# A change to a kernel

A Trainium2 kernel in Tile for eight cores. Each change is traced through the code before it is run; then its result is given, and at the end why.

## The inputs

From the reference program:

~~~python
kernel_name = 'mk_decoder_postln_d1_seqx_r4_f066ce'
~~~

The reference program's inputs, by name, type and shape, before any split over the cores:

~~~text
x: bfloat16 [8, 512, 256]
ctx_1024: bfloat16 [8, 512, 256]
L0_attn_Wq: bfloat16 [256, 256]
L0_attn_bq: bfloat16 [256]
L0_attn_Wk: bfloat16 [256, 256]
L0_attn_bk: bfloat16 [256]
L0_attn_Wv: bfloat16 [256, 256]
L0_attn_bv: bfloat16 [256]
L0_attn_Wp: bfloat16 [256, 256]
L0_attn_bp: bfloat16 [256]
L0_xattn_W_Q: bfloat16 [16, 256, 64]
L0_xattn_W_K: bfloat16 [16, 256, 64]
L0_xattn_W_V: bfloat16 [16, 256, 64]
L0_xattn_W_O: bfloat16 [16, 64, 256]
L0_xattn_b_Q: bfloat16 [16, 64]
L0_xattn_b_K: bfloat16 [16, 64]
L0_xattn_b_V: bfloat16 [16, 64]
L0_xattn_b_O: bfloat16 [256]
L0_ffn_Wg: bfloat16 [8, 256]
L0_ffn_W1: bfloat16 [8, 512, 256]
L0_ffn_b1: bfloat16 [8, 512]
L0_ffn_W2: bfloat16 [8, 512, 256]
L0_ffn_b2: bfloat16 [8, 512]
L0_ffn_W3: bfloat16 [8, 256, 512]
L0_ffn_b3: bfloat16 [8, 256]
~~~

## The kernel

This version passes the check below.

~~~python
import concourse.bass as bass
import concourse.tile as tile
from concourse import mybir
BF = mybir.dt.bfloat16
F32 = mybir.dt.float32
I32 = mybir.dt.int32
I16 = mybir.dt.int16
ALU = mybir.AluOpType
ACT = mybir.ActivationFunctionType
AX = mybir.AxisListType
ET = mybir.EngineType
ALL8 = ("core_a", "core_b", "hbm")
RG = [list(range(8))]
MAGIC = 1.5 * 2.0**20
def input_shard_spec():
    return {
        "x": (ALL8, None, None),
        "ctx_1024": (ALL8, None, None),
        "L0_xattn_W_Q": (ALL8, None, None),
        "L0_xattn_W_K": (ALL8, None, None),
        "L0_xattn_W_V": (ALL8, None, None),
        "L0_ffn_W1": (ALL8, None, None),
        "L0_ffn_W2": (ALL8, None, None),
        "L0_ffn_W3": (ALL8, None, None),
    }
def kernel(tc, ins, outs):
    nc = tc.nc
    with (
        tc.sbuf_pool(name="cst", bufs=1) as cst,
        tc.sbuf_pool(name="wk", bufs=2) as wk,
        tc.psum_pool(name="pp", bufs=2) as pp,
        tc.manual_schedule(engines={ET.PE, ET.Activation, ET.DVE, ET.Pool}),
    ):
        body(tc, nc, ins, outs[0], cst, wk, pp)
def body(tc, nc, ins, out, cst, wk, pp):
    V, S, G, T = nc.vector, nc.scalar, nc.gpsimd, nc.tensor
    def big(name, shape=(128, 2, 512), dt=F32):
        return pp.tile(list(shape), dt, name=name, tag="big", bufs=2)
    def mm(name, shape=(128, 512), dt=F32):
        return pp.tile(list(shape), dt, name=name, tag="mm", bufs=2)
    def zb(name, shape=(128, 512), dt=F32):
        return pp.tile(list(shape), dt, name=name, tag="z", bufs=2)
    def tmpf(name, shape=(128, 512), dt=F32):
        return wk.tile(list(shape), dt, name=name, tag="tmpf", bufs=4)
    ident = cst.tile([128, 128], BF, name="ident")
    G.memset(ident[:], 0.0)
    G.affine_select(out=ident[:], in_=ident[:], compare_op=ALU.not_equal, fill=1.0, base=0,
                    pattern=[[-1, 128]], channel_multiplier=1)
    wqkv_sh = cst.tile([128, 3, 2, 2, 64], BF, name="wqkv_sh")
    x_nat = cst.tile([128, 4, 256], BF, name="x_nat", tag="x_nat")
    ctx_nat = cst.tile([128, 4, 256], BF, name="ctx_nat")
    wa = cst.tile([128, 2, 4, 256], BF, name="wa", tag="wa")
    w12n = cst.tile([128, 2, 4, 256], BF, name="w12n", tag="acc")
    w3n = cst.tile([128, 2, 512], BF, name="w3n")
    wo = cst.tile([128, 8, 256], BF, name="wo")
    bfree = cst.tile([1, 4, 256], BF, name="bfree")
    brow = cst.tile([82, 128], BF, name="brow")
    bkn = cst.tile([8, 128], BF, name="bkn")
    wgn = cst.tile([8, 256], BF, name="wgn")
    b3n = cst.tile([8, 256], BF, name="b3n")
    def ldw(q, i, n):
        q.dma_start(out=wqkv_sh[:, i], in_=ins[f"L0_xattn_W_{n}"].rearrange("h (ko p) d -> p h ko d", p=128))
    def lda(q, i, n):
        q.dma_start(out=wa[:, :, i, :], in_=ins[f"L0_attn_W{n}"].rearrange("(o p) d -> p o d", p=128))
    nc.sync.dma_start(out=x_nat[:], in_=ins["x"][0].rearrange("(o p) d -> p o d", p=128))
    S.preload_act_table_set("exp_and_others")
    ldw(nc.sync, 0, "K")
    ldw(nc.sync, 1, "V")
    lda(nc.scalar, 0, "k")
    ldw(nc.scalar, 2, "Q")
    lda(nc.sync, 1, "v")
    nc.sync.dma_start(out=ctx_nat[:], in_=ins["ctx_1024"][0].rearrange("(o p) d -> p o d", p=128))
    lda(nc.sync, 2, "q")
    nc.scalar.dma_start(out=bkn[:], in_=ins["L0_xattn_b_K"].rearrange("(j a) d -> j (a d)", a=2))
    lda(nc.sync, 3, "p")
    for i in range(2):
        nc.sync.dma_start(out=w12n[:, i], in_=ins[f"L0_ffn_W{i + 1}"][0].rearrange("(o p) h -> p o h", p=128))
    nc.sync.dma_start(out=w3n[:], in_=ins["L0_ffn_W3"][0].rearrange("(o p) f -> p o f", p=128))
    wz = cst.tile([128, 512], BF, name="wz")
    V.memset(wz[:], 0.0)
    ones = cst.tile([1, 128], BF, name="ones")
    V.memset(ones[:], 1.0)
    mhalf = cst.tile([128, 4], F32, name="mhalf")
    V.memset(mhalf[:], -0.5)
    def fill(ap, n):
        for i in range(n):
            T.matmul(ap, lhsT=wz[:, 0:128], rhs=wz[:], start=True, stop=True)
    def tpose(dst, blocks, cp, ps):
        for i, b in enumerate(blocks):
            T.transpose(ps[:, i, :], b, ident[:])
        cp(dst, ps[:, :len(blocks), :])
    def tp8(name, alloc):
        return alloc(name, (128, 8, 128), BF)
    vcopy = lambda o, i: V.tensor_copy(o, i)
    scopy = lambda o, i: S.copy(o, i)
    w8 = cst.tile([128, 3, 2, 2, 64], BF, name="w8")
    wall = cst.tile([128, 8, 768], BF, name="wall", tag="wall")
    c8 = cst.tile([128, 4, 256], BF, name="c8")
    bdmask = cst.tile([128, 128], F32, name="bdmask")
    kv_ps = []
    with tc.collective(replica_groups=RG, shared_outs=[wall[:]], sems=1, stream="a") as cc:
        G.dma_start(out=bfree[:, 0, :], in_=ins["L0_attn_bk"][:].unsqueeze(0))
        G.dma_start(out=bfree[:, 1, :], in_=ins["L0_attn_bv"][:].unsqueeze(0))
        G.dma_start(out=brow[80:82, :], in_=ins["L0_attn_bq"].rearrange("(o p) -> o p", p=128))
        G.dma_start(out=bfree[:, 2, :], in_=ins["L0_attn_bp"][:].unsqueeze(0))
        G.dma_start(out=brow[64:72, :], in_=ins["L0_xattn_b_Q"].rearrange("(j a) d -> j (a d)", a=2))
        G.dma_start(out=brow[72:80, :], in_=ins["L0_xattn_b_V"].rearrange("(j a) d -> j (a d)", a=2))
        G.dma_start(out=brow[0:32, :], in_=ins["L0_ffn_b1"].rearrange("e (o p) -> (e o) p", p=128))
        G.dma_start(out=brow[32:64, :], in_=ins["L0_ffn_b2"].rearrange("e (o p) -> (e o) p", p=128))
        G.memset(bdmask[:], 1.0)
        G.affine_select(out=bdmask[:], in_=bdmask[:], compare_op=ALU.is_ge, fill=0.0, base=0,
                        pattern=[[-16, 8], [0, 16]], channel_multiplier=1)
        G.affine_select(out=bdmask[:], in_=bdmask[:], compare_op=ALU.is_ge, fill=0.0, base=15,
                        pattern=[[16, 8], [0, 16]], channel_multiplier=-1)
        e8 = tmpf("r8e", (128, 3, 256), BF)
        t8 = wk.tile([128, 1024], F32, name="r8t", bufs=1)
        for w in range(3):
            src = wqkv_sh[:, w].rearrange("p h k d -> p (h k d)")
            t = t8[:, w * 256:(w + 1) * 256]
            V.tensor_scalar(e8[:, w].bitcast(I16), src.bitcast(I16), 0x7F80, None, op0=ALU.bitwise_and)
            V.tensor_scalar(e8[:, w], e8[:, w], 2.0**-6, MAGIC, op0=ALU.max, op1=ALU.mult)
            V.tensor_tensor(t, src, e8[:, w], op=ALU.add)
            V.tensor_tensor(w8[:, w].rearrange("p k h d -> p h k d"), t.rearrange("p (h k d) -> p h k d", h=2, k=2),
                            e8[:, w].rearrange("p (h k d) -> p h k d", h=2, k=2), op=ALU.subtract)
        inc = cc.remote_dma_broadcast_einops(wall[:], w8[:].rearrange("p w k h d -> p (w k h d)"), remote_sem=cc.sems[0], repeat="R p f -> S p R f")
        G.memset(wo[:, 0, 0:1], 0.0)
        nc.sync.dma_start(out=wo[:], in_=ins["L0_xattn_W_O"].rearrange("h d m -> (h d) m").rearrange("(o p) m -> p o m", p=128))
        cc.wait_inc(cc.sems[0], inc, acquire=[wall[:]])
    wallv = wall[:].rearrange("p r (w k c) -> p r w k c", w=3, k=2)
    wt = cst.tile([128, 24, 128], BF, name="wt")
    wmoe = cst.tile([128, 8, 24, 128], BF, name="wmoe")
    xT = cst.tile([128, 2, 4, 128], BF, name="xT", tag="xT")
    pre = big("pre")
    kvps = [(zb("kps0", (128, 2, 256)), big("vps0", (128, 2, 256))), (zb("kps1", (128, 2, 256)), big("vps1", (128, 2, 256)))]
    fill(pre[:, 0, :], 5)
    for tg in range(2):
        tpose(xT[:, :, tg * 2:tg * 2 + 2, :], [x_nat[:, to, o * 128:(o + 1) * 128] for o in range(2) for to in (2 * tg, 2 * tg + 1)],
              lambda d, p: S.copy(d, p.rearrange("p (a b) c -> p a b c", a=2)), mm("xtp", (128, 4, 128), BF))
    xTv = xT[:].rearrange("p a b c -> p a (b c)")
    fill(pre[:, 0, :], 2)
    kvn = cst.tile([128, 4, 2, 256], BF, name="kvn", tag="kvn")
    bcol = cst.tile([128, 90], F32, name="bcol")
    for tg in range(2):
        pk, pv_ = kvps[tg]
        for w, pb in ((0, pk), (1, pv_)):
            for i in range(2):
                to = tg * 2 + i
                for o in range(2):
                    T.matmul(pb[:, i, :], lhsT=xT[:, o, to, :], rhs=wa[:, o, w, :], start=(o == 0), stop=False)
                T.matmul(pb[:, i, :], lhsT=ones[:], rhs=bfree[:, w, :], start=False, stop=True)
        ek = tmpf("ek", (128, 2, 256))
        S.activation(ek[:], pk[:], ACT.Exp)
        rk = tmpf("rk", (128, 2, 256))
        S.activation(rk[:], pk[:], ACT.Relu)
        S.copy(kvn[:, tg * 2:tg * 2 + 2, 1, :], pv_[:])
        V.scalar_tensor_tensor(kvn[:, tg * 2:tg * 2 + 2, 0, :], in0=ek[:], scalar=1.0, in1=rk[:], op0=ALU.min, op1=ALU.add)
        if tg == 0:
            csrc = ctx_nat[:].rearrange("p a b -> p (a b)")
            ec = wk.tile([128, 1024], BF, name="r8c", bufs=1)
            V.tensor_scalar(ec[:].bitcast(I16), csrc.bitcast(I16), 0x7F80, None, op0=ALU.bitwise_and)
            V.tensor_scalar(ec[:], ec[:], 2.0**-6, MAGIC, op0=ALU.max, op1=ALU.mult)
            G.tensor_tensor(t8[:], csrc, ec[:], op=ALU.add)
            G.tensor_tensor(c8[:].rearrange("p a b -> p (a b)"), t8[:], ec[:], op=ALU.subtract)
            G.dma_start(out=wgn[:], in_=ins["L0_ffn_Wg"][:])
            G.dma_start(out=b3n[:], in_=ins["L0_ffn_b3"][:])
            G.dma_start(out=bfree[:, 3, :], in_=ins["L0_xattn_b_O"][:].unsqueeze(0))
    bps = zb("bps", (128, 90), BF)
    T.transpose(bps[:, 0:82], brow[:], ident[:82, :82])
    T.transpose(bps[:, 82:90], bkn[:], ident[:8, :8])
    V.tensor_copy(bcol[:], bps[:])
    qT1 = cst.tile([128, 2, 512], BF, name="qT1")
    qe = []
    for m in range(2):
        ps = mm("qps")
        for o in range(2):
            T.matmul(ps[:], lhsT=wa[:, o, 2, m * 128:(m + 1) * 128], rhs=xTv[:, o, :], start=(o == 0), stop=(o == 1))
        qe.append((tmpf("eq"), tmpf("rq"), ps))
    S.activation(qe[0][0][:], qe[0][2][:], ACT.Exp, bias=bcol[:, 80:81])
    V.tensor_scalar(qe[0][1][:], qe[0][2][:], bcol[:, 80:81], 0.0, op0=ALU.add, op1=ALU.max)
    S.activation(qe[1][1][:], qe[1][2][:], ACT.Relu, bias=bcol[:, 81:82])
    S.activation(qe[1][0][:], qe[1][2][:], ACT.Exp, bias=bcol[:, 81:82])
    kvbd = cst.tile([128, 2, 128], BF, name="kvbd")
    for m in range(2):
        ps = big("bdps", (128, 128))
        for to in range(4):
            T.matmul(ps[:], lhsT=kvn[:, to, 0, m * 128:(m + 1) * 128], rhs=kvn[:, to, 1, m * 128:(m + 1) * 128], start=(to == 0), stop=(to == 3))
        V.tensor_tensor(kvbd[:, m, :], ps[:], bdmask[:], op=ALU.mult)
    def q1(h):
        for m in range(2):
            t = slice(h * 256, h * 256 + 256)
            V.scalar_tensor_tensor(qT1[:, m, t], in0=qe[m][0][:, t], scalar=1.0, in1=qe[m][1][:, t], op0=ALU.min, op1=ALU.add)
    q1(0)
    x1 = cst.tile([128, 4, 256], F32, name="x1")
    x8 = cst.tile([128, 4, 256], BF, name="x8")
    x8T = [cst.tile([128, 2, 2, 128], BF, name=f"x8T{h}") for h in range(2)]
    a1s = []
    oT1 = cst.tile([128, 2, 2, 256], BF, name="oT1")
    def init(h):
        ps = zb("a1ps", (128, 2, 256))
        a1s.append(ps)
        T.matmul(ps[:], lhsT=ones[:], rhs=bfree[:, 2:3, :].to_broadcast([1, 2, 256]), start=True, stop=False)
        for i in range(2):
            T.matmul(ps[:, i, :], lhsT=ident[:], rhs=x_nat[:, h * 2 + i, :], start=False, stop=False)
    c8T = cst.tile([128, 2, 512], BF, name="c8T")
    kT = cst.tile([128, 8, 512], BF, name="kT")
    vv = cst.tile([128, 4, 16, 65], BF, name="vv")
    G.memset(vv[:, :, :, 64:65], 1.0)
    def kproj(j):
        ps = mm("kps")
        for o in range(2):
            T.matmul(ps[:], lhsT=wallv[:, j, 0, o, :], rhs=c8T[:, o, :], start=(o == 0), stop=(o == 1))
        S.activation(kT[:, j, :], ps[:], ACT.Identity, bias=bcol[:, 82 + j:83 + j])
    def vproj(to, g, cp):
        ps = mm("vps")
        for o in range(2):
            T.matmul(ps[:], lhsT=c8T[:, o, to * 128:(to + 1) * 128], rhs=wallv[:, 4 * g:4 * g + 4, 1, o, :], start=(o == 0), stop=(o == 1))
        cp(vv[:, to, 8 * g:8 * g + 8, 0:64], ps[:].rearrange("p (b c) -> p b c", c=64))
    def ln_bn(srcs):
        sts = []
        for s in srcs:
            st = wk.tile([128, 6], F32, name="lnst", bufs=4)
            V.bn_stats(out=st[:], in_=s)
            sts.append(st)
        return sts
    def ln_agg(sts, mv=None, rs=None):
        n = len(sts)
        if mv is None:
            mv = wk.tile([128, n, 2], F32, name="lnmv", bufs=3)
            rs = wk.tile([128, n], F32, name="lnrs", bufs=3)
        for i, st in enumerate(sts):
            V.bn_aggr(out=mv[:, i, :], in_=st[:])
        V.tensor_scalar(rs[:], mv[:, :, 1], 1e-5, None, op0=ALU.add)
        G.tensor_tensor(rs[:], rs[:], mhalf[:, :n], op=ALU.pow)
        return mv, rs
    def ln_stats(srcs, mv=None, rs=None):
        return ln_agg(ln_bn(srcs), mv, rs)
    def ln_apply(dst, s, st, i):
        V.tensor_scalar(dst, s, st[0][:, i, 0:1], st[1][:, i:i + 1], op0=ALU.subtract, op1=ALU.mult)
    def ln1a(h):
        return ln_bn([a1s[h][:, i, :] for i in range(2)])
    def ln1b(h, st, engines):
        e = tmpf("x8e", (128, 2, 256))
        t = tmpf("x8t", (128, 2, 256))
        for i in range(2):
            to = h * 2 + i
            ln_apply(x1[:, to, :], a1s[h][:, i, :], st, i)
            yield
            V.tensor_scalar(e[:, i].bitcast(I32), x1[:, to, :].bitcast(I32), 0x7F800000, None, op0=ALU.bitwise_and)
            V.tensor_scalar(e[:, i], e[:, i], 2.0**-6, MAGIC, op0=ALU.max, op1=ALU.mult)
            yield
        for i, E in enumerate(engines):
            E.tensor_tensor(t[:, i], x1[:, h * 2 + i, :], e[:, i], op=ALU.add)
            E.tensor_tensor(x8[:, h * 2 + i, :], t[:, i], e[:, i], op=ALU.subtract)
            yield
    def x8tr(h, cp=None):
        tpose(x8T[h][:].rearrange("p a b c -> p (a b) c"), [x8[:, h * 2 + i, o * 128:(o + 1) * 128] for o in range(2) for i in range(2)],
              cp or vcopy, mm("x8p", (128, 4, 128), BF))
    def wtr(i, cp):
        if i < 2:
            blocks = [w12n[:, i, fo, ho * 128:(ho + 1) * 128] for ho in range(2) for fo in range(4)]
        else:
            blocks = [w3n[:, ho, fo * 128:(fo + 1) * 128] for fo in range(4) for ho in range(2)]
        tpose(wt[:, i * 8:i * 8 + 8, :], blocks, cp, tp8("wtp", big))
    def o1(h):
        po = [mm("o1ps", (128, 256)) for m in range(2)]
        for m in range(2):
            T.matmul(po[m][:], lhsT=kvbd[:, m, :], rhs=qT1[:, m, h * 256:(h + 1) * 256], start=True, stop=True)
        S.copy(oT1[:, h, 0, :], po[0][:])
        S.copy(oT1[:, h, 1, :], po[1][:])
    def a1(h):
        for i in range(2):
            for m in range(2):
                T.matmul(a1s[h][:, i, :], lhsT=oT1[:, h, m, i * 128:(i + 1) * 128], rhs=wa[:, m, 3, :], start=False, stop=(m == 1 and i == 1))
    init(0)
    o1(0)
    q1(1)
    wtr(0, scopy)
    a1(0)
    sts = ln1a(0)
    init(1)
    o1(1)
    st0 = ln_agg(sts)
    ps = tp8("ctp", big)
    for i, (o, to) in enumerate((o, to) for o in range(2) for to in range(4)):
        T.transpose(ps[:, i, :], c8[:, to, o * 128:(o + 1) * 128], ident[:])
    S.copy(c8T[:].rearrange("p a (b c) -> p (a b) c", c=128), ps[:])
    a1(1)
    for _ in ln1b(0, st0, (G, V)):
        pass
    kproj(0)
    kproj(1)
    wtr(1, scopy)
    vproj(0, 0, scopy)
    x8tr(0)
    wtr(2, scopy)
    qT = [cst.tile([128, 8, 256], BF, name=f"qT{h}") for h in range(2)]
    zT = [cst.tile([128, 8, 2, 128], BF, name=f"zT{h}", tag=("kvn", "zT1")[h]) for h in range(2)]
    pTs = {}
    OFF = {0: 0, 1: 256, 2: 512, 3: 768}
    def qproj(h, j, onact=False):
        ps = mm("qxps", (128, 256))
        for o in range(2):
            T.matmul(ps[:], lhsT=wallv[:, j, 2, o, :], rhs=x8T[h][:, o], start=(o == 0), stop=(o == 1))
        if onact:
            S.activation(qT[h][:, j, :], ps[:], ACT.Identity, bias=bcol[:, 64 + j:65 + j])
        else:
            V.tensor_scalar(qT[h][:, j, :], ps[:], bcol[:, 64 + j:65 + j], None, op0=ALU.add)
    def score(h, j, g):
        if g == h * 0:
            pTs[h, j] = wk.tile([128, 2, 384 + 512 * h], BF, name="pT", tag=f"pT{h}", bufs=4 - h)
        pT = pTs[h, j]
        diag = g == h
        n = 384 if diag else 512
        lo = g * 512
        ps = big("sps")
        for b in range(2):
            kt = g * 2 + b
            q0 = 128 if diag and b else 0
            for hh in range(2):
                T.matmul(ps[:, hh, b * 256:b * 256 + 256 - q0], lhsT=kT[64 * hh:64 * hh + 64, j, kt * 128:kt * 128 + 128],
                         rhs=qT[h][64 * hh:64 * hh + 64, j, q0:256], start=True, stop=True)
        S.activation(pT[:, :, lo:lo + n], ps[:, :, :n], ACT.Exp, scale=0.125)
        if diag:
            blk = pT[:, :, lo:lo + n].rearrange("p h (b c) -> p h b c", c=128)[:, :, 0::2, :]
            G.affine_select(out=blk, in_=blk, compare_op=ALU.is_ge, fill=0.0, base=0, pattern=[[0, 2], [0, 2], [1, 128]], channel_multiplier=-1)
    zn = [cst.tile([128, 2, 1024], BF, name=f"zn{h}", tag=("wa", "zn1")[h]) for h in range(2)]
    rall = cst.tile([128, 2, 8, 4, 1], F32, name="rall")
    def pv(h, j):
        pT = pTs[h, j]
        zps = zb("zps", (128, 2, 2, 65))
        for qt in range(2):
            for hh in range(2):
                for kt in range(2 * h + qt + 1):
                    o = OFF[kt] + (qt * 128 if kt != 2 * h + 1 else 0)
                    T.matmul(zps[:, qt, hh, :], lhsT=pT[:, hh, o:o + 128], rhs=vv[:, kt, 2 * j + hh, :],
                             start=(kt == 0), stop=(kt == 2 * h + qt))
        zf = zps[:].rearrange("p a b c -> p (a b) c")
        V.reciprocal(rall[:, h, j], zf[:, :, 64:65])
        V.tensor_tensor(zn[h][:, :, j * 128:(j + 1) * 128].rearrange("p a (b c) -> p a b c", c=64), zps[:, :, :, 0:64],
                        rall[:, h, j].rearrange("p (a b) c -> p a b c", a=2).to_broadcast([128, 2, 2, 64]), op=ALU.mult)
    def ztr(h, jp):
        ps = zb("ztp", (128, 2, 2, 128), BF)
        for p in range(2):
            j = 2 * jp + p
            for qt in range(2):
                T.transpose(ps[:, p, qt, :], zn[h][:, qt, j * 128:(j + 1) * 128], ident[:])
        for p in range(2):
            j = 2 * jp + p
            V.tensor_scalar(zT[h][:, j], ps[:, p], bcol[:, 72 + j:73 + j], None, op0=ALU.add)
    x2b = cst.tile([128, 4, 256], BF, name="x2b")
    x2T = [cst.tile([128, 2, 2, 128], BF, name=f"x2T{h}") for h in range(2)]
    acc = cst.tile([128, 4, 256], F32, name="acc", tag="acc")
    comb = cst.tile([128, 4, 8], F32, name="comb")
    lst = [cst.tile([1, 10], I32, name=f"lst{h}") for h in range(2)]
    use = [cst.tile([1, 9], I32, name=f"use{h}") for h in range(2)]
    dsc = cst.tile([1, 8], F32, name="dsc")
    G.iota(dsc[:], pattern=[[1, 8]], base=2**23, channel_multiplier=0, allow_small_or_imprecise_dtypes=True)
    n16 = cst.tile([128, 1], BF, name="n16")
    G.memset(n16[:], 16.0)
    wgT = cst.tile([128, 2, 8], BF, name="wgT")
    def consts():
        gps = mm("gps", (128, 2, 8), BF)
        for o in range(2):
            T.transpose(gps[:, o, :], wgn[:, o * 128:(o + 1) * 128], ident[:8, :8])
        V.tensor_copy(wgT[:], gps[:])
    def keep(name, shape, dt=F32):
        return [cst.tile(shape, dt, name=f"{name}{h}") for h in range(2)]
    res = [cst.tile([128, 2, 256], F32, name=f"res{h}", tag=("xT", "x_nat")[h]) for h in range(2)]
    res_mv, res_rs = keep("rmv", [128, 2, 2]), keep("rrs", [128, 2])
    lgs, m8s, ges, d8s = (keep(n, [128, 2, 8]) for n in ("lg", "m8", "ge", "d8"))
    acts, cbs, cTs = keep("act", [128, 9], BF), keep("cb", [128, 2, 8], BF), keep("cT", [8, 2, 128], BF)
    def guard():
        mx = wk.tile([128, 2], F32, name="gmx", bufs=1)
        bits = rall[:].rearrange("p h a b c -> p (h a b c)").bitcast(I32)
        V.tensor_reduce(out=mx[:, 0:1], in_=bits, op=ALU.max, axis=AX.X)
        V.tensor_reduce(out=mx[:, 1:2], in_=bits, op=ALU.min, axis=AX.X)
        V.tensor_scalar(mx[:, 0:1], mx[:, 0:1], float(0x69045951), None, op0=ALU.is_ge)
        V.scalar_tensor_tensor(acts[1][:, 8:9], in0=mx[:, 1:2], scalar=float(0x0DA24260), in1=mx[:, 0:1], op0=ALU.is_lt, op1=ALU.max)
    def safe(h):
        with tc.For_i(0, 8, iteration_sync="reg_based") as j:
            for qt in range(2):
                q0 = h * 256 + qt * 128
                zr = zb("zr", (128, 2, 64))
                zs = wk.tile([128, 2, 64], BF, name="zs", bufs=1)
                for hh in range(2):
                    P = slice(64 * hh, 64 * hh + 64)
                    ps = mm("srow")
                    qz = wk.tile([128, 128], BF, name="qz", bufs=1)
                    V.memset(qz[:], 0.0)
                    V.tensor_copy(qz[P, :], qT[h][P, bass.ds(j, 1), qt * 128:qt * 128 + 128].rearrange("p a b -> p (a b)"))
                    T.matmul(ps[:], lhsT=qz[:], rhs=kT[:, bass.ds(j, 1), :].rearrange("p a b -> p (a b)"), start=True, stop=True)
                    sc = tmpf("sc")
                    V.tensor_scalar(sc[:], ps[:], 0.125, None, op0=ALU.mult)
                    G.affine_select(out=sc[:], in_=sc[:], compare_op=ALU.is_ge, fill=-1000.0, base=q0, pattern=[[-1, 512]], channel_multiplier=1)
                    nm = wk.tile([128, 2], F32, name="nm", bufs=1)
                    V.tensor_reduce(out=nm[:, 0:1], in_=sc[:], op=ALU.max, axis=AX.X)
                    V.tensor_scalar(nm[:, 0:1], nm[:, 0:1], -1.0, None, op0=ALU.mult)
                    S.activation(sc[:], sc[:], ACT.Exp, bias=nm[:, 0:1], accum_out=nm[:, 1:2])
                    V.reciprocal(nm[:, 1:2], nm[:, 1:2])
                    pn = wk.tile([128, 512], BF, name="pn", bufs=1)
                    V.tensor_scalar(pn[:], sc[:], nm[:, 1:2], None, op0=ALU.mult)
                    pt = mm("ptp", (128, 4, 128), BF)
                    for kt in range(4):
                        T.transpose(pt[:, kt, :], pn[:, kt * 128:(kt + 1) * 128], ident[:])
                    ptn = wk.tile([128, 4, 128], BF, name="ptn", bufs=1)
                    V.tensor_copy(ptn[:], pt[:])
                    for kt in range(4):
                        T.matmul(zr[:, hh, :], lhsT=ptn[:, kt, :], rhs=vv[:, kt, bass.ds(j * 2 + hh, 1), 0:64].rearrange("p a b -> p (a b)"), start=(kt == 0), stop=(kt == 3))
                V.tensor_copy(zs[:], zr[:])
                zt = mm("ztr", (128, 128), BF)
                T.transpose(zt[:], zs[:].rearrange("p a b -> p (a b)"), ident[:])
                V.tensor_scalar(zT[h][:, bass.ds(j, 1), qt, :].rearrange("p a b -> p (a b)"), zt[:], bv8[:, bass.ds(j, 1)], None, op0=ALU.add)
        with tc.For_i(0, 1, iteration_sync="reg_based"):
            g = post(h)
            for _ in range(13):
                next(g)
        with tc.For_i(0, 8, iteration_sync="reg_based") as e:
            stage((h, e), None)
            last(h, e)
    V.memset(acts[0][:], 0.0)
    def post(h):
        sl = slice(h * 2, h * 2 + 2)
        pb = mm("ops", (128, 2, 256))
        r, lg, m8, ge, d8, act, cb, cT = (t[h] for t in (res, lgs, m8s, ges, d8s, acts, cbs, cTs))
        for i in range(2):
            for j in range(8):
                T.matmul(pb[:, i, :], lhsT=zT[h][:, j, i, :], rhs=wo[:, j, :], start=(j == 0), stop=False)
                if j == 3 or (j == 7 and i == 0):
                    if j == 7:
                        T.matmul(pb[:, i, :], lhsT=ones[:], rhs=bfree[:, 3, :], start=False, stop=True)
                    yield
        T.matmul(pb[:, 1, :], lhsT=ones[:], rhs=bfree[:, 3, :], start=False, stop=True)
        V.tensor_tensor(r[:], pb[:], x1[:, sl, :], op=ALU.add)
        st = ln_stats([r[:, i, :] for i in range(2)], res_mv[h], res_rs[h])
        yield
        for i in range(2):
            ln_apply(x2b[:, h * 2 + i, :], r[:, i, :], st, i)
        yield
        tpose(x2T[h][:].rearrange("p a b c -> p (a b) c"), [x2b[:, h * 2 + i, o * 128:(o + 1) * 128] for o in range(2) for i in range(2)],
              scopy, mm("x2p", (128, 4, 128), BF))
        yield
        ps = mm("gps2", (128, 2, 8))
        for i in range(2):
            for o in range(2):
                T.matmul(ps[:, i, :], lhsT=x2T[h][:, o, i, :], rhs=wgT[:, o, :], start=(o == 0), stop=(o == 1))
        V.tensor_copy(lg[:], ps[:])
        for i in range(2):
            V.max(out=m8[:, i, :], in_=lg[:, i, :])
        V.tensor_tensor(ge[:], lg[:], m8[:, :, 1:2].to_broadcast([128, 2, 8]), op=ALU.is_ge)
        V.tensor_tensor(act[:, 0:8], ge[:, 0, :], ge[:, 1, :], op=ALU.max)
        yield
        cnt = mm("cnt", (1, 9))
        T.matmul(cnt[:], lhsT=n16[:], rhs=act[:], start=True, stop=True)
        key = wk.tile([1, 8], F32, name="key", bufs=1)
        k8 = wk.tile([1, 8], F32, name="k8", bufs=1)
        V.scalar_tensor_tensor(key[:], in0=cnt[:, 0:8], scalar=16.0, in1=dsc[:], op0=ALU.min, op1=ALU.add)
        V.max(out=k8[:], in_=key[:])
        V.tensor_scalar(lst[h][:, 0:8], k8[:].bitcast(I32), 7, None, op0=ALU.bitwise_and)
        V.tensor_scalar(use[h][:, 0:8], k8[:].bitcast(I32), 16, None, op0=ALU.bitwise_and)
        V.tensor_scalar(use[h][:, 8:9], cnt[:, 8:9], 0.0, 16.0, op0=ALU.add, op1=ALU.min)
        yield
        nact = wk.tile([1, 2], F32, name="nact", bufs=1)
        wgt = wk.tile([1, 9], F32, name="wgt", bufs=1)
        cum = wk.tile([1, 8], F32, name="cum", bufs=1)
        num = wk.tile([1, 8], F32, name="num", bufs=1)
        G.memset(wgt[:, 8:9], 0.0)
        G.tensor_copy(wgt[:, 0:8], use[h][:, 0:8])
        G.tensor_copy(cum[:], use[h][:, 0:8])
        G.tensor_copy(num[:], lst[h][:, 0:8])
        G.memset(wgt[:, 0:3], 16.0)
        G.tensor_tensor(wgt[:, 0:8], wgt[:, 0:8], wgt[:, 1:9], op=ALU.subtract)
        G.tensor_tensor(num[:], wgt[:, 0:8], num[:], op=ALU.mult)
        G.tensor_tensor(cum[:, 0:4], cum[:, 0:4], cum[:, 4:8], op=ALU.add)
        G.tensor_tensor(cum[:, 0:2], cum[:, 0:2], cum[:, 2:4], op=ALU.add)
        G.tensor_tensor(nact[:, 0:1], cum[:, 0:1], cum[:, 1:2], op=ALU.add)
        G.tensor_tensor(num[:, 0:4], num[:, 0:4], num[:, 4:8], op=ALU.add)
        G.tensor_tensor(num[:, 0:2], num[:, 0:2], num[:, 2:4], op=ALU.add)
        G.tensor_tensor(nact[:, 1:2], num[:, 0:1], num[:, 1:2], op=ALU.add)
        G.tensor_scalar(lst[h][:, 8:10], nact[:], 1 / 16, None, op0=ALU.mult)
        yield
        md = wk.tile([128, 2, 1], F32, name="md", bufs=1)
        V.tensor_tensor(md[:], m8[:, :, 0:1], m8[:, :, 1:2], op=ALU.add)
        V.scalar_tensor_tensor(d8[:], in0=md[:].to_broadcast([128, 2, 8]), scalar=-0.5, in1=lg[:], op0=ALU.mult, op1=ALU.add)
        S.activation(d8[:], d8[:], ACT.Tanh)
        yield
        V.tensor_scalar(d8[:], d8[:], 0.5, 0.5, op0=ALU.mult, op1=ALU.add)
        V.tensor_tensor(comb[:, sl, :], d8[:], ge[:], op=ALU.mult)
        V.tensor_copy(cb[:], comb[:, sl, :])
        yield
        cps2 = mm("cps2", (8, 2, 128), BF)
        for i in range(2):
            T.transpose(cps2[:, i, :], cb[:, i, :], ident[:])
        V.tensor_copy(cT[:], cps2[:])
        yield
        bp3 = mm("bps3", (128, 2, 256))
        for i in range(2):
            T.matmul(bp3[:, i, :], lhsT=cT[:, i, :], rhs=b3n[:], start=True, stop=True)
        for i in range(2):
            V.scalar_tensor_tensor(acc[:, h * 2 + i, :], in0=r[:, i, :], scalar=st[1][:, i:i + 1], in1=bp3[:, i, :], op0=ALU.mult, op1=ALU.add)
        yield
    def step(g):
        next(g, None)
    qproj(0, 0)
    qproj(0, 1)
    score(0, 0, 0)
    st1 = ln_agg(ln1a(1))
    l1 = ln1b(1, st1, (G, V))
    kproj(2)
    score(0, 1, 0)
    qproj(0, 2)
    step(l1)
    vproj(1, 0, scopy)
    kproj(3)
    step(l1)
    K = lambda j: (lambda: kproj(j))
    VP = lambda t, g: (lambda: vproj(t, g, scopy))
    VD = lambda t, g: (lambda: vproj(t, g, vcopy))
    Q = lambda j: (lambda: qproj(1, j))
    units = [[K(4)], [K(5)], [K(6), VP(0, 1)], [VP(1, 1)], [K(7)], [VP(2, 0), lambda: x8tr(1, scopy)], [VP(3, 0), Q(0)], [Q(1), VP(2, 1)]]
    for j in range(8):
        for u in units[j]:
            u()
        if j + 2 < 8:
            score(0, j + 2, 0)
        if j + 3 < 8:
            qproj(0, j + 3)
        if j == 7:
            score(1, 0, 0)
        pv(0, j)
        if j < 4:
            step(l1)
        if j % 2 == 0 and j:
            ztr(0, j // 2 - 1)
    with tc.collective(replica_groups=RG, shared_outs=[wmoe[:]], sems=1, stream="b") as cc:
        inc = cc.remote_dma_broadcast_einops(wmoe[:].rearrange("p r a b -> p r (a b)"), wt[:].rearrange("p a b -> p (a b)"),
                                             remote_sem=cc.sems[0], repeat="R p f -> S p R f")
        cc.wait_inc(cc.sems[0], inc, acquire=[wmoe[:]])
    vproj(3, 1, vcopy)
    score(1, 0, 1)
    consts()
    ztr(0, 3)
    pa = post(0)
    slots = {(0, 1): 1, (1, 0): 1, (1, 1): 1, (2, 0): 1, (3, 0): 1, (4, 0): 1, (4, 1): 1, (5, 1): 1}
    for j in range(8):
        if j + 1 < 8:
            score(1, j + 1, 0)
        if j + 2 < 8:
            qproj(1, j + 2)
        for _ in range(slots.get((j, 0), 0)):
            step(pa)
        if j + 1 < 8:
            score(1, j + 1, 1)
        if j:
            pv(1, j - 1)
        for _ in range(slots.get((j, 1), 0)):
            step(pa)
        if j > 2 and j % 2 and j < 7:
            ztr(1, (j - 3) // 2)
    dm = cst.tile([128, 1], F32, name="dm")
    bv8 = bcol[:, 72:80]
    S.activation(dm[:], pTs[1, 7][:, 0, 0:1], ACT.Silu)
    step(pa)
    step(pa)
    ENG = [ET.PE, ET.Activation, ET.DVE]
    WHY = "the count less one and the expert numbers are 0 to 7 by their making"
    def load(ap, mx, engines=None):
        _, vals = nc.values_load_multi_w_load_instructions(ap, engines=engines or ENG, min_val=0, max_val=mx, skip_runtime_bounds_check_because=WHY)
        return vals
    b1v = bcol[:, 0:32].rearrange("p (e f) -> p e f", f=4)
    b2v = bcol[:, 32:64].rearrange("p (e f) -> p e f", f=4)
    hT = [cst.tile([128, 256], BF, name=f"hT{i}") for i in range(4)]
    def up1(h, e, fo, alloc=None):
        gvp = (alloc or (mm if fo % 2 else big))("gvp", (128, 2, 256))
        for w in range(2):
            for o in range(2):
                T.matmul(gvp[:, w, :], lhsT=wmoe[:, bass.ds(e, 1), w * 8 + o * 4 + fo, :].rearrange('p a b -> p (a b)'), rhs=x2T[h][:, o], start=(o == 0), stop=(o == 1))
        return gvp
    def up2(e, fo, gvp):
        s = wk.tile([128, 256], BF, name="sil", bufs=3)
        S.activation(s[:], gvp[:, 0, :], ACT.Silu, bias=b1v[:, bass.ds(e, 1), fo])
        if fo == 1:
            v = wk.tile([128, 256], BF, name="vlin", bufs=2)
            S.activation(v[:], gvp[:, 1, :], ACT.Identity, bias=b2v[:, bass.ds(e, 1), fo])
            G.tensor_tensor(hT[fo][:], v[:], s[:], op=ALU.mult)
        else:
            V.scalar_tensor_tensor(hT[fo][:], in0=gvp[:, 1, :], scalar=b2v[:, bass.ds(e, 1), fo], in1=s[:], op0=ALU.add, op1=ALU.mult)
    def down(e, eo, fo, i, s=None):
        T.matmul(eo[:, i if s is None else s, :], lhsT=hT[fo][:, i * 128:(i + 1) * 128], rhs=wmoe[:, bass.ds(e, 1), 16 + fo * 2:18 + fo * 2, :].rearrange('p e a b -> p (e a b)'), start=(fo == 0 and (s is not None or i == 0)), stop=(fo == 3 and (s is not None or i == 1)))
    def combine(h, e, eo, i, s=None):
        to = h * 2 + i
        V.scalar_tensor_tensor(acc[:, to, :], in0=eo[:, i if s is None else s, :], scalar=comb[:, to, bass.ds(e, 1)], in1=acc[:, to, :], op0=ALU.mult, op1=ALU.add)
    def stage(cur, prev, hooks={}, posts={}, lead=False):
        if prev is not None:
            eo = zb("eo", (128, 2, 256))
        for fo in range(4):
            g = up1(cur[0], cur[1], fo) if lead and fo == 0 else None
            if prev is not None:
                for i in range(2):
                    down(prev[1], eo, fo, i)
            if cur is not None:
                g = g or up1(cur[0], cur[1], fo)
                hooks.get(fo, list)()
                up2(cur[1], fo, g)
            if prev is not None and fo == 3:
                for i in range(2):
                    combine(prev[0], prev[1], eo, i)
            posts.get(fo, list)()
    def last(h, e):
        eo = [zb("eo", (128, 1, 256)) for i in range(2)]
        for i in range(2):
            for fo in range(4):
                down(e, eo[i], fo, i, 0)
            combine(h, e, eo[i], i, 0)
    def uses(h):
        return load(use[h][0:1, 3:5], 16, mybir.ALL_ENGINES)
    def rest_of(h, u, e2, e3):
        with tc.If(u[0] > 0):
            stage((h, e3), (h, e2))
            with tc.If(u[1] > 0):
                (n,) = load(lst[h][0:1, 8:9], 8, mybir.ALL_ENGINES)
                with tc.For_i(4, n, iteration_sync="reg_based") as k:
                    e = load(lst[h][0:1, bass.ds(k - 1, 2)], 7)
                    stage((h, e[1]), (h, e[0]))
    y0 = cst.tile([128, 512], BF, name="y0")
    every0 = cst.tile([128, 8, 512], BF, name="every0", tag="wall")
    y1 = [cst.tile([128, 260], BF, name=f"y1{i}") for i in range(2)]
    every1 = [cst.tile([128, 8, 260], BF, name=f"every1{i}") for i in range(2)]
    for t in y1:
        G.memset(t[:, 256:260], 0.0)
    def fin(cc):
        st = ln_stats([acc[:, i, :] for i in range(2)])
        yield
        for i in range(2):
            ln_apply(y0[:, i * 256:(i + 1) * 256], acc[:, i, :], st, i)
        yield cc.remote_dma_broadcast_einops(every0[:], y0[:], remote_sem=cc.sems[0], repeat="R p f -> S p R f")
    def fin1(cc, e):
        sts = []
        if e is not None:
            eo = [alloc("eo", (128, 1, 256)) for alloc in (zb, mm)]
            for i, fo in ((0, 0), (0, 1), (0, 2), (1, 0), (1, 1), (1, 2), (0, 3), (1, 3)):
                down(e, eo[i], fo, i, 0)
        for i in range(2):
            if e is not None:
                combine(1, e, eo[i], i, 0)
            sts.append(ln_bn([acc[:, 2 + i, :]]))
            if i == 0:
                sts[0] = ln_agg(sts[0])
        for i in range(2):
            ln_apply(y1[i][:, 0:256], acc[:, 2 + i, :], sts[i], 0)
            if i == 0:
                sts[1] = ln_agg(sts[1])
            inc = cc.remote_dma_broadcast_einops(every1[i][:], y1[i][:], remote_sem=cc.sems[i], repeat="R p f -> S p R f")
            incs1.append(inc)
        for i in range(2):
            cc.wait_inc(cc.sems[i], incs1[i], acquire=[every1[i][:]])
    incs1 = []
    def store(i, src):
        nc.sync.dma_start(out=out[:, i * 128:i * 128 + 128, :].rearrange("r p d -> p r d"), in_=src)
    va = load(lst[0][0:1, 0:4], 7)
    pc = post(1)
    st_ = lambda: step(pc)
    sa = lambda: step(pa)
    st2 = lambda: (st_(), st_())
    n = lambda *fs: (lambda: [f() for f in fs])
    e = va[0]
    gs = [up1(0, e, 0, mm)]
    ztr(1, 2)
    pv(1, 7)
    gs += [up1(0, e, 1, mm), up1(0, e, 2, big)]
    ztr(1, 3)
    up2(e, 0, gs[0])
    up2(e, 1, gs[1])
    gs.append(up1(0, e, 3, big))
    sa()
    up2(e, 2, gs[2])
    up2(e, 3, gs[3])
    guard()
    n(st_, st_, st_, sa, st_)()
    with tc.collective(replica_groups=RG, shared_outs=[every0[:]], sems=1, stream="a") as cc:
        stage((0, va[1]), (0, va[0]), {}, {0: sa, 1: st_, 3: st_})
        ua = uses(0)
        stage((0, va[2]), (0, va[1]), {0: st_}, {2: st_, 3: st_})
        (ea,) = load(lst[0][0:1, 9:10], 7)
        rest_of(0, ua, va[2], va[3])
        ub = uses(1)
        vb = load(lst[1][0:1, 0:4], 7)
        fa = fin(cc)
        stage((1, vb[0]), (0, ea), {}, {1: n(st_, st_)}, lead=True)
        incs = []
        stage((1, vb[1]), (1, vb[0]), {0: lambda: (st_(), step(fa)), 3: lambda: incs.append(next(fa))}, {2: st_})
        cc.wait_inc(cc.sems[0], incs[0], acquire=[every0[:]])
    with tc.collective(replica_groups=RG, shared_outs=[t[:] for t in every1], sems=2, stream="b") as cc:
        for i in range(2):
            store(i, every0[:, :, i * 256:(i + 1) * 256])
        stage((1, vb[2]), (1, vb[1]))
        (eb,) = load(lst[1][0:1, 9:10], 7)
        rest_of(1, ub, vb[2], vb[3])
        V.tensor_copy(y1[1][0:1, 256:257], use[1][:, 8:9])
        fin1(cc, eb)
    for i in range(2):
        store(2 + i, every1[i][:, :, 0:256])
    flag = cst.tile([1, 1], I32, name="flag")
    V.tensor_reduce(out=flag[:], in_=every1[1][0:1, :, 256], op=ALU.max, axis=AX.X)
    (fl,) = load(flag[:], 16, mybir.ALL_ENGINES)
    with tc.If(fl > 0):
        for h in range(2):
            safe(h)
        with tc.collective(replica_groups=RG, shared_outs=[every0[:]], sems=1, stream="a") as cc:
            f = fin(cc)
            step(f)
            inc = next(f)
            cc.wait_inc(cc.sems[0], inc, acquire=[every0[:]])
        for i in range(2):
            store(i, every0[:, :, i * 256:(i + 1) * 256])
        incs1.clear()
        with tc.collective(replica_groups=RG, shared_outs=[t[:] for t in every1], sems=2, stream="b") as cc:
            fin1(cc, None)
        for i in range(2):
            store(2 + i, every1[i][:, :, 0:256])
~~~

## The check

Each version is built for the chip and then run in the instruction-level simulator with its race detector on. The run must end, and the outputs must be finite and agree with the reference within bounds. A version can fail by a data race, a semaphore race, a deadlock, NaN or inf, wrong values, a read of memory that it has not written, or a refusal by the build. The simulator fills memory that was never written with NaN and refuses most reads of bytes that still belong to an earlier tile. Tile gives a tile its slot at its first write; tiles of one tag take their slots in the order in which the code first writes them, while other ready work may be reordered; a deadlock over slots is found when the kernel is built.

## Change 1, to the kernel above

~~~diff
--- before.py
+++ after.py
@@ -600,9 +600,11 @@
             if cur is not None:
                 g = g or up1(cur[0], cur[1], fo)
                 hooks.get(fo, list)()
+                if prev is not None and fo == 3:
+                    combine(prev[0], prev[1], eo, 0)
                 up2(cur[1], fo, g)
             if prev is not None and fo == 3:
-                for i in range(2):
+                for i in range(0 if cur is None else 1, 2):
                     combine(prev[0], prev[1], eo, i)
             posts.get(fo, list)()
     def last(h, e):
~~~

### Trace

1. Hunk, first part: inside `if cur is not None:`, after the hook and before `up2(cur[1], fo, g)`, a `combine(prev[0], prev[1], eo, 0)` is added for `fo == 3`. It touches the PSUM tile `eo` (tag "z"), `comb`, and `acc[:, 2h, :]`. Second part: the later loop starts at 1 when `cur` exists and at 0 otherwise. No new tile, tag, semaphore or shape.

2. How often does each half run? With both `cur` and `prev`: the new line does i=0, and `range(1, 2)` does i=1, so once each. With `cur` None: the new line is skipped and `range(0, 2)` does both. With `prev` None, as in `stage((h, e), None)` in `safe`: both guards are false and the unbound `eo` is never evaluated. Nothing is doubled or lost.

3. Does the early read see a finished sum? `eo` is [128, 2, 256] fp32, 2048 bytes, one bank. At fo=0, i=0 `down` has start=True; it clears the written-bits of the whole bank, and the i=1 columns then overwrite on their first write. At fo=1 and 2 both halves add. At fo=3 the loop `for i in range(2): down(prev[1], eo, fo, i)` issues both matmuls, the second with stop=True, before `up1`, the hook and the new combine. So the last write to either half is traced before the read, and the dependency tracker makes DVE wait for it. Closed by that loop standing above `if cur is not None`.

4. A bank conflict? After fo=3 no matmul of this stage writes `eo`; `up1` at fo=3 writes a `gvp` from tag "mm". The skill says PSUM must be guarded by bank and quadrant; two live tiles never share a bank here. The next "z" tile in that slot waits for the release of `eo`, whose last reader is still combine i=1. ACT in `up2` reads only `gvp`. No engine meets DVE in the bank of `eo`.

5. Could the DVE order under `manual_schedule` make a cycle? Old DVE order at fo=3: hook, `hT[3]` product, combine 0, combine 1. New: hook, combine 0, `hT[3]` product, combine 1. Combine 0 needs the fo=3 downs on PE. Those need the previous stage's `hT[3]`, written by an earlier DVE instruction. PE's `up1` for fo=3 needs an "mm" slot freed by earlier readers: fo=1 is read through ACT, and any `post` tiles lie earlier in the code. None of these waits for the product behind combine 0. No cycle.

6. Is `acc` written before the earlier combine? `post` has yields: 3, then stats, apply, transpose, gate, count, nact, md, d8, cT, acc: 13 steps. For `pa`: slots give 8, two more make 10, `sa()` 11, the `n(...)` line 12, and `{0: sa}` of the first full stage 13, at fo=0. `comb` came at step 11. Combine 0 at fo=3 follows both.

7. For `pc`: 4 steps in `n(...)`; `1: st_` and `3: st_` make 6; next stage 7, 8, 9; the lead stage's `n(st_, st_)` 11; the stage with prev (1, vb[0]) has hook 0 as 12 and post 2 as 13. Post 2 precedes fo=3, so `acc[:, 2]` and `acc[:, 3]` exist. That stage's hook 3, `next(fa)`, runs before combine 0 and touches `acc[:, 0:2]` only through finished stats and `ln_apply`; combine 0 there writes `acc[:, 2]`. Disjoint.

8. Is the order of sums on `acc` altered? Each stage still updates each row block once, in stage order, so the values are identical. The `fin` reads of `acc[:, 0:2]` start in the stage after the one with prev (0, ea), after both halves. In `rest_of`, the loop trip k=4 and later ones use `e[0]` as prev, with its register loaded before `stage`; the early combine reads the same register.

9. Operands: `scalar_tensor_tensor` with one PSUM input, one SBUF tensor and a [128, 1] scalar, all from partition 0, is the same instruction as before, only sooner. The new DVE neighbours, the `hT[3]` product and combine 1, share no written bytes with it: `hT[3]` against `acc`, and `acc` blocks 2h and 2h+1.

10. Weighing: no fault followed from any step. The riskiest new access is the early read of `eo[:, 0, :]`, closed by both fo=3 `down` calls standing above it. The forecast is a pass.

Verdict before the run: it passes the check (chance of passing: 96 in 100).

### Result

The version passed the check.

## Why change 1 passed

A near version read memory that it had not written, or went out of bounds:

~~~text
concourse.bass_interp.WorkerFailure: Worker process crashed during simulation: 1 (exit code 1), 2 (exit code 1), 3 (exit code 1), 4 (exit code 1), 5 (exit code 1), 6 (exit code 1), 7 (exit code 1), 8 (exit code 1)
Worker 1 raised RuntimeError: Attempt to read data for sbuf tensor acc_414 (id: 68) accessed memory that's potentially conflicting with
- w12n_114 (line 53, id: 11)
(The other workers' errors are in this exception's `raised`, and on stderr.)
~~~

From that version to this one:

~~~diff
--- before.py
+++ after.py
@@ -595,15 +595,16 @@
         for fo in range(4):
             g = up1(cur[0], cur[1], fo) if lead and fo == 0 else None
-            if prev is not None and fo < 3:
-                for k in (2, 3) if fo == 2 else (fo,):
-                    for i in range(2):
-                        down(prev[1], eo, k, i)
-            if prev is not None and fo == 2:
+            if prev is not None:
                 for i in range(2):
-                    combine(prev[0], prev[1], eo, i)
+                    down(prev[1], eo, fo, i)
             if cur is not None:
                 g = g or up1(cur[0], cur[1], fo)
                 hooks.get(fo, list)()
+                if prev is not None and fo == 3:
+                    combine(prev[0], prev[1], eo, 0)
                 up2(cur[1], fo, g)
+            if prev is not None and fo == 3:
+                for i in range(0 if cur is None else 1, 2):
+                    combine(prev[0], prev[1], eo, i)
             posts.get(fo, list)()
     def last(h, e):
~~~

The change could most easily have broken at `acc`, which shares tag "acc" with `w12n`: 4,096 bytes per partition each, in one slot. `acc[:, 2:4]` is first written by step 13 of `post(1)`. Steps of `pc` run as 4 in the `n(...)` line, 2 in the next stage, 3 in the one after, 2 in the lead stage, then hook 0 as step 12 and `{2: st_}` as step 13, in the stage `(1, vb[1]), (1, vb[0])`. Posts run at the end of a trip, so the seed is traced in trip fo=2, after that trip's other work.

Here both combines stand under `fo == 3`, one trip later, so they read a seeded `acc`. The near version ran `combine` under `fo == 2`, before `posts.get(fo, list)()`. Its `combine` took `acc[:, 2, :]` as `in1` while those bytes were still `w12n[:, 1]`. The message names `acc_414` and `w12n_114`; it gives no instruction, but the code leaves only this combine as the reader, since nothing else reads `acc[:, 2:4]` before its seed and `fin` reads only `acc[:, 0:2]`, which `post(0)` has seeded. Tile tracks accesses in the code's order, so it cannot order a read after a write traced later.

The deciding rule, that most reads of bytes still holding an earlier tile are refused, comes from the message and the stated check. The `eo` sum is also complete: both `down` calls of fo=3 precede the combine.

On a chip. No chip run of this version is shown, and a pass in the simulator leaves that open.

The trace in hindsight. The forecast was right. Step 7 decided it: its 13-step count and "Post 2 precedes fo=3" are exactly what separates this version from the near one. Step 6 closes the same point for `post(0)`, whose step 13 is post 0 of the first full stage. Recounting both chains gives 13 and agrees with the trace. Step 10 named the read of `eo[:, 0, :]` as the riskiest access, whereas the near run puts the narrow margin at the seed of `acc`, one trip ahead of the combine. The pass leaves no open doubt about the slot order on DVE and PE in step 5. No step rested on left-out lines.

To carry over. When an accumulate is moved earlier inside a stage with interleaved hooks and posts, count the generator steps to the one that first writes the accumulator, and check that it is traced before the moved read.
